# A change to a kernel

A Trainium2 kernel in raw Bass. Each change is traced through the code before it is run; then its result is given, and at the end why.

## The inputs

From the reference program:

~~~python
kernel_name = 'mk_gnn_resnorm_d1_gnn_r8_823984'
_drawn_inputs = setup_inputs
def setup_inputs(seed: int=0):
    np.random.seed(seed)
    _w = jnp.asarray
    def _rec_inputs():
        import jax
        import jax.numpy as jnp
        _gk = jax.random.key(seed)
        x = -0.000202 + 1 * jax.random.normal(jax.random.fold_in(_gk, 1), (6250, 128), jnp.float32)
        src = jax.random.randint(jax.random.fold_in(_gk, 2), (100000,), 0, 6250, jnp.int32)
        dst = jax.random.randint(jax.random.fold_in(_gk, 3), (100000,), 0, 6250, jnp.int32)
        _o = jnp.argsort(dst, stable=True)
        src = src[_o]
        dst = dst[_o]
        edge_attr_128 = -8.16379e-05 + 0.999858 * jax.random.normal(jax.random.fold_in(_gk, 12), (100000, 128), jnp.float32)
        return (x, src, dst, edge_attr_128)
    x, src, dst, edge_attr_128 = _rec_inputs()
    def _L0_gnn_setup():
        import jax, jax.numpy as jnp
        import numpy as np
        N_NODES = 6250
        N_EDGES = 100000
        D = 128
        RRELU_SLOPE = (1.0 / 8.0 + 1.0 / 3.0) / 2.0
        def _layer(h, edge_feats, src, dst, deg, iso, Wn, Ws, Wi, num_nodes):
            msg = (h[src] + edge_feats) @ Wn.T
            agg = jax.ops.segment_sum(msg, dst, num_segments=num_nodes)
            agg = agg / jnp.maximum(deg, 1.0)[:, None]
            self_msg = jnp.where(iso[:, None], h @ Wi.T, h @ Ws.T)
            x = agg + self_msg
            return jnp.where(x >= 0, x, RRELU_SLOPE * x)
        key = jax.random.key(seed)
        ks = jax.random.split(key, 10)
        s = 1.0 / np.sqrt(D)
        return {'node_feats': jax.random.normal(ks[0], (N_NODES, D), dtype=jnp.float32), 'edge_feats': jax.random.normal(ks[1], (N_EDGES, D), dtype=jnp.float32), 'src': jax.random.randint(ks[2], (N_EDGES,), 0, N_NODES, dtype=jnp.int32), 'dst': jax.random.randint(ks[3], (N_EDGES,), 0, N_NODES, dtype=jnp.int32), 'Wn0': jax.random.uniform(ks[4], (D, D), jnp.float32, -s, s), 'Ws0': jax.random.uniform(ks[5], (D, D), jnp.float32, -s, s), 'Wi0': jax.random.uniform(ks[6], (D, D), jnp.float32, -s, s), 'Wn1': jax.random.uniform(ks[7], (D, D), jnp.float32, -s, s), 'Ws1': jax.random.uniform(ks[8], (D, D), jnp.float32, -s, s), 'Wi1': jax.random.uniform(ks[9], (D, D), jnp.float32, -s, s)}
    _L0_gnn_all = _L0_gnn_setup()
    _L0_gnn_in = {k: v for k, v in _L0_gnn_all.items() if k in ('Wn0', 'Ws0', 'Wi0', 'Wn1', 'Ws1', 'Wi1')}
    del _L0_gnn_all
    return {'x': x, 'src': src, 'dst': dst, 'edge_attr_128': edge_attr_128, 'L0_gnn_Wn0': _L0_gnn_in['Wn0'], 'L0_gnn_Ws0': _L0_gnn_in['Ws0'], 'L0_gnn_Wi0': _L0_gnn_in['Wi0'], 'L0_gnn_Wn1': _L0_gnn_in['Wn1'], 'L0_gnn_Ws1': _L0_gnn_in['Ws1'], 'L0_gnn_Wi1': _L0_gnn_in['Wi1']}
def setup_inputs(seed=0):
    import zlib
    import numpy as np
    out = dict(_drawn_inputs(seed))
    spreads = {}
    factors = {}
    for name, (base, spread) in spreads.items():
        noise = np.random.default_rng([zlib.crc32(name.encode()), seed]).standard_normal(out[name].shape)
        drawn = base * np.exp(spread * noise) if base else spread * noise
        out[name] = jnp.asarray(drawn.astype(out[name].dtype))
    for name, factor in factors.items():
        out[name] = (out[name] * factor).astype(out[name].dtype)
    return out
~~~

## The kernel

This version passes the check below. Parts that the changes do not touch are left out, as marked.

~~~python
import concourse.bass as bass
from concourse import mybir
from contextlib import ExitStack
def plan_layer0(kept, used, beats, buffers, per_chunk, tiles, tiles_per_beat, head):
    plain = [g for g in kept if g not in used]
    jobs, first = [], list(used)
    while first or plain:
        for some, count in ((first, 2), (plain, 1)):
            jobs += some[:count]
            del some[:count]
    total = len(jobs) * per_chunk
    builds, pieces, built = [], [], 0
    build_beat, done_beat = {}, {}
    waiting = [j for j, g in enumerate(jobs) if g in used]
    k, tile = 0, 0
    while built < total or waiting:
        now = []
        while len(now) < 4 and built < min(total, head + (k + 1) * (total - head) // beats):
            j = built // per_chunk
            if j >= buffers and jobs[j - buffers] in used and done_beat.get(j - buffers, k) >= k:
                break
            now.append(built)
# ... lines 23 to 38 left out
def gnn_resnorm_kernel(nc, x_rows, x_cols, src, dst, edges, wn0, ws0, wi0, wn1, ws1, wi1, out):
    f32, i32 = mybir.dt.float32, mybir.dt.int32
    bf16, f16 = mybir.dt.bfloat16, mybir.dt.float16
    ALU, ACT, AX = mybir.AluOpType, mybir.ActivationFunctionType, mybir.AxisListType
    EPS = 1e-5
    SLOPE = (1.0 / 8.0 + 1.0 / 3.0) / 2.0
    P = 128
    D = x_rows.shape[1]
    N = out.shape[0]
    TILES = -(-N // P)
    COLS = x_rows.shape[0]
    TRIO = 3 * P
    TRIOS = COLS // TRIO
    CHUNKS = src.shape[1]
    SUB = 4
    WINDOWS = CHUNKS // SUB
    GC = 16
    GW = GC // SUB
    GROUPS = CHUNKS // GC
    STEPS = GROUPS // 3
    W = 40
    CW = 13
    UP = 7
    SPAN = 144
    CLEAN = 24
    PARTS = 3
    CUT = 7
    CUTS = TILES // CUT
    FEATS = 5
    ROWS = 5
    HOT = 4
    CODES = CW * TILES
    BANKS = 3
    BUFFERS = 3
    AHEAD = 6
    TW = 64
    GENERAL = 2 * SUB
    TRIED = COLS // TW
    ROUNDS = CHUNKS // GENERAL
    assert GROUPS == 3 * STEPS + 1 and TRIOS == STEPS + 1 and TILES % CUT == 0
    assert COLS == TRIOS * TRIO and CHUNKS % GENERAL == 0 and N + P + SPAN <= COLS
    EDGES = 100000
    assert CHUNKS == -(-EDGES // (GC * P)) * GC
    REAL_CHUNKS = -(-EDGES // P)
    KEEPABLE = [g for g in range(3 * STEPS) if g % 3 != 2]
    KEPT = [g for g in KEEPABLE if g not in (40,)]
    USED = sorted([g for g in KEPT if g % 3 == 0] + [7, 19, 31, 43])
    JOBS, BUILDS, MULTIPLIED, BUILT_BEAT, DONE_BEAT = plan_layer0(KEPT, USED, 188, BUFFERS, GC, TILES, 5.6, 8)
    USED_JOBS = [j for j, g in enumerate(JOBS) if g in USED]
    FIRST_COL = {g: i * GC for i, g in enumerate(KEEPABLE)}
    COUNTED = len(KEEPABLE) * GC
    LAST_MULTIPLY = max(DONE_BEAT.values())
    ORDER0 = [(3 * u + i, j) for u in range(STEPS) for j in range(GW) for i in range(3)]
    ORDER0 += [(GROUPS - 1, j) for j in range(GW)]
    RAW = ROWS
    SPLIT_RATE = 0.4
    ORDER1 = [(g, j) for g in range(GROUPS) if g not in KEPT for j in range(GW)]
    GATHERED = [n for n, (g, j) in enumerate(ORDER0) if g not in USED]
    GATHERED += [WINDOWS + n for n in range(len(ORDER1))]
    GATHER_OF = {n: r for r, n in enumerate(GATHERED)}
    PIECES = len(KEPT) * CUTS
    SPREAD = len(ORDER1) - GW
    PIECES1 = [min(PIECES, k * PIECES // SPREAD) for k in range(len(ORDER1) + 1)]
    READY = [[], []]
# ... lines 103 to 111 left out
    SLOW = {"inputs": 0, "degrees": 1, "invert": 2, "products": 3, "activate": 4, "parts": 5, "last_part": 6,
            "turn": 5, "keep": 6, "keep_turned": 7}
    FAST = {"inputs": 0, "degrees": 1, "invert": 1, "products": 2, "activate": 2, "parts": 3, "last_part": 3,
            "turn": 3, "keep": 3, "keep_turned": 4}
    STAGE = {(0, name, READY[0][u] + (FAST if u >= TRIOS - 2 else SLOW)[name]): u
             for u in range(TRIOS) for name in SLOW}
    LATER = {"inputs": -2, "self": -1, "products": 1, "activate": 2, "normalize": 3}
    STAGE.update({(1, name, max(READY[1][u] + after, 0)): u for u in range(TRIOS) for name, after in LATER.items()})
    assert len(STAGE) == TRIOS * (len(SLOW) + len(LATER))
    BEATS = [max(READY[0][-1] + 6, len(BUILDS)), READY[1][-1] + 5]
# ... lines 122 to 127 left out
    SPLIT_OF = {k: i for i, k in enumerate(SPLIT)}
    x_parts_rows = nc.dram_tensor("x_parts_rows", (P + TILES * P, PARTS * D), bf16, kind="Internal").ap()
    h_parts_rows = nc.dram_tensor("h_parts_rows", (P + TILES * P, PARTS * D), bf16, kind="Internal").ap()
    counts_kept = nc.dram_tensor("counts_kept", (len(KEEPABLE), P, TILES * SPAN), bf16, kind="Internal").ap()
    h_cols = nc.dram_tensor("h_cols", (P, COLS), f32, kind="Internal").ap()
    ctx = ExitStack()
    with ctx:
        def sb(name, shape, dt=f32):
            return ctx.enter_context(nc.sbuf_tensor(name, shape, dt))
        def sem(name):
            return ctx.enter_context(nc.semaphore(name))
        SUM, DEG = range(2)
        sums = sb("sums", [P, 2, COLS])
        h_parts = sb("h_parts", [P, TILES, PARTS, D], bf16)
        counts = sb("counts", [P, BUFFERS, TILES, SPAN], bf16)
        tables = counts[:, :, :, :].rearrange("p b t s -> p (b t s)").bitcast(f32)
        TABLES = tables.shape[1] // CHUNKS
# ... lines 145 to 150 left out
        idx = sb("idx", [P, CHUNKS], i32)
# ... lines 152 to 154 left out
        before = sb("before", [P, COUNTED])
# ... lines 156 to 167 left out
        rows = sb("rows", [P, ROWS * SUB, PARTS * D], bf16)
# ... lines 169 to 196 left out
        def bank(name, n=1):
            return ctx.enter_context(nc.psum_tensor(name, [P, n, 512], f32))
        ps_win = [bank(f"ps_win{i}") for i in range(2)]
        ps_count = bank("ps_count", BANKS)
        ps_dense = bank("ps_dense")
        ps_node = bank("ps_node")
        ps_self = bank("ps_self")
        HALF = CHUNKS // 2
# ... lines 205 to 208 left out
        setup_step = sem("setup_step")
# ... lines 210 to 220 left out
        rows_gathered = [sem(f"rows_gathered{j}") for j in range(ROWS)]
# ... lines 222 to 267 left out
        def upper(t):
            if len(t.shape) == 2:
                return t.bitcast(bf16).rearrange("p (d two) -> p d two", two=2)[:, :, 1]
            return t.bitcast(bf16).rearrange("p c (d two) -> p c d two", two=2)[:, :, :, 1]
        def lower(t):
            return t.bitcast(bf16).rearrange("p c (d two) -> p c d two", two=2)[:, :, :, 0]
        def raw_rows(i):
            return rows[:, i, :].bitcast(f32)[:, 0:D]
        def at(v, n=1):
            return bass.ds(v, n)
        def zero(v):
            return isinstance(v, int) and v == 0
        def load_flag(engine):
            return nc.values_load(general[0:1, 0:1], engines=(engine,), min_val=0, max_val=1)
        def by_tile(t):
            return t.rearrange("(t p) d -> p t d", p=P)
        def of_kept(t):
            return t[:, 0:STEPS * 3 * GC].rearrange("p (s c) -> p s c", c=3 * GC)[:, :, 0:2 * GC]
        def steps(t):
            return t[:, :].rearrange("p (s c) -> p s c", c=2 * GC)
        def chunk_of(n):
            g, j = (ORDER0 + ORDER1)[n]
            return g * GC + SUB * j
        def chunks_in(n):
            return min(SUB, REAL_CHUNKS - chunk_of(n))
        def rows_of(r):
            return 16 * sum(chunks_in(GATHERED[i]) for i in range(r % ROWS, r + 1, ROWS))
        def dense_bank(nth):
            if nth < len(USED):
                return ps_dense[:, 0, 0:SPAN]
            return ps_count[:, (nth - len(USED)) % BANKS, 0:SPAN]
        def real(u):
            return 3 if u < TRIOS - 1 else TILES + 1 - 3 * u
        def trio_cols(u):
            return at(u * TRIO, real(u) * P)
        def by_row(t):
            return t.rearrange("p (t d) -> p t d", d=D)
        @block.sync
        def _(sp):
            def load_weights(layer):
                if layer:
                    sp.wait_ge(self_out, TRIOS)
                    sp.wait_ge(node_out, TRIOS)
                for k, w in enumerate(((wn0, ws0, wi0), (wn1, ws1, wi1))[layer]):
                    sp.dma_start(wts[:, k, :], w[:, :]).then_inc(wts_loaded, 16)
            def load_feats(chunk, slot):
                sp.dma_start(feats[:, SUB * slot:SUB * (slot + 1), :],
                             edges[:, at(chunk, SUB), :]).then_inc(feats_loaded[slot], 16)
            sp.dma_start(src_raw.bitcast(i32), src[:, :]).then_inc(src_loaded, 16)
            sp.dma_start(dst_raw.bitcast(i32), dst[:, :]).then_inc(dst_loaded, 16)
# ... lines 318 to 320 left out
            load_weights(0)
            sp.wait_ge(setup_step, setup_marks["zeros"])
            sp.dma_start(x_parts_rows[0:P, :], zeros[:, 0:PARTS * D // 2].bitcast(bf16)).then_inc(x_parts_stored, 16)
            for i in range(CUTS):
# ... lines 325 to 333 left out
            def load_h(layer, u):
                n = layer * TRIOS + u
                if n:
                    sp.wait_ge(self_out, n)
                sp.dma_start(h_in[:, 0:real(u) * P], (x_cols, h_cols)[layer][:, trio_cols(u)]).then_inc(h_loaded, 16)
            def load_x(layer, u):
                n = layer * TRIOS + u
                if n:
                    sp.wait_ge(x_taken, n)
                sp.dma_start(by_row(x_trio[:, 0:real(u) * D]), by_tile(x_rows[trio_cols(u), :])).then_inc(x_loaded, 16)
            def store_counts(j):
                sp.wait_ge(piece_kept, 2 * GC * (j + 1))
                sp.dma_start(counts_kept[FIRST_COL[JOBS[j]] // GC, :, :],
                             counts[:, j % BUFFERS, :, :].rearrange("p t s -> p (t s)")
                             ).then_inc(counts_stored[j % BUFFERS], 16)
            def load_parts(i):
                r = slice(P + P * CUT * i, P + P * CUT * (i + 1))
                sp.wait_ge(group_multiplied, len(USED))
                sp.wait_ge(parts_stored, 16 * min(-(-r.stop // TRIO), TRIOS))
                sp.dma_start(h_parts[:, CUT * i:CUT * (i + 1), :, :].rearrange("p t k d -> p t (k d)"),
                             by_tile(h_parts_rows[r, :])).then_inc(parts_loaded[i], 16)
            def load_counts(q):
                i, cut = divmod(q, CUTS)
                if q == 0:
                    sp.wait_ge(group_multiplied, len(USED))
                    for b in range(BUFFERS):
                        sp.wait_ge(counts_stored[b], 16 * len(JOBS[b::BUFFERS]))
                if q >= BUFFERS * CUTS:
                    sp.wait_ge(cut_multiplied, q - BUFFERS * CUTS + 1)
                t = slice(CUT * cut, CUT * (cut + 1))
                sp.dma_start(counts[:, i % BUFFERS, t, :].rearrange("p t s -> p (t s)"),
                             counts_kept[FIRST_COL[KEPT[i]] // GC, :, CUT * cut * SPAN:CUT * (cut + 1) * SPAN]
                             ).then_inc(counts_loaded[q % (BUFFERS * CUTS)], 16)
# ... lines 367 to 407 left out
        def _(pool):
# ... lines 409 to 414 left out
            nc.gpsimd.iota(lanes[:, :], [[1, P]], base=0, channel_multiplier=-1,
                           allow_small_or_imprecise_dtypes=True).then_inc(iotas_made, 1)
            nc.gpsimd.memset(sums[:, SUM, 0:10 * TRIO], 0.0).then_inc(sums_zeroed, 1)
            def gather(table, indices, slot, count=SUB):
                pool.sem_inc(pool_step, 1)
                for c in range(count):
                    nc.gpsimd.indirect_dma_start(
                        rows[:, SUB * slot + c, :], None, table[:, :],
                        bass.IndirectOffsetOnAxis(ap=indices[:, c:c + 1], axis=0)).then_inc(rows_gathered[slot], 16)
            def stored(layer):
                if layer == 0:
                    pool.wait_ge(x_parts_stored, 16 * (CUTS + 1))
                else:
                    pool.wait_ge(parts_stored, 16 * TRIOS)
            pool.wait_ge(setup_step, setup_marks["idx"])
            for r, n in enumerate(GATHERED[:RAW]):
                for c in range(SUB):
                    nc.gpsimd.indirect_dma_start(
                        raw_rows(SUB * r + c), None, x_rows[:, :],
                        bass.IndirectOffsetOnAxis(ap=idx[:, chunk_of(n) + c:chunk_of(n) + c + 1], axis=0)
                    ).then_inc(rows_gathered[r], 16)
            pool.wait_ge(setup_done, 1)
            flag = load_flag(mybir.EngineType.Pool)
            with pool.If(flag == 0):
                for r, n in enumerate(GATHERED):
                    if r < RAW:
                        continue
                    layer = int(n >= WINDOWS)
                    if r == RAW or (layer and GATHERED[r - 1] < WINDOWS):
                        stored(layer)
                    if r >= ROWS:
                        pool.wait_ge(window_summed, GATHERED[r - ROWS] + 1)
                    chunk = chunk_of(n)
                    gather((x_parts_rows, h_parts_rows)[layer], idx[:, chunk:chunk + SUB], r % ROWS, chunks_in(n))
            with pool.Else():
                for j in range(ROWS):
                    pool.wait_ge(rows_gathered[j], 16 * SUB)
                for layer, table in enumerate((x_parts_rows, h_parts_rows)):
                    stored(layer)
# ... lines 454 to 458 left out
        def _(dve):
            def setup(ins):
                ins.then_inc(setup_step, 1)
                done[0] += 1
                return done[0]
# ... lines 464 to 471 left out
            assert setup(nc.vector.tensor_scalar(idx[:, :], src_i, float(P), None, ALU.add)) == setup_marks["idx"]
            dve.wait_ge(dst_loaded, 16)
            n_dst = setup(nc.vector.tensor_scalar(dst_f, dst_raw.bitcast(i32), float(N), None, ALU.min))
            setup_marks["bases"] = n_dst
            dve.wait_ge(setup_step, n_dst)
            bases = dst_f[0:1, :]
            setup(nc.vector.tensor_scalar(base_i[:, :], bases.rearrange("p (k c) -> p k c", c=SUB)[:, :, 0],
# ... lines 479 to 485 left out
            for i in range(CUTS + 1):
                if i < CUTS:
                    t = slice(CUT * i, CUT * (i + 1))
                    dve.wait_ge(x_part[0], i + 1)
                    nc.vector.tensor_tensor(x_stage[i], x_stage[i], h_parts[:, t, 0, :],
                                            ALU.subtract).then_inc(x_rest, 1)
                if i:
                    t = slice(CUT * (i - 1), CUT * i)
                    dve.wait_ge(x_part[1], i)
                    nc.vector.tensor_tensor(h_parts[:, t, 2, :], x_stage[i - 1], h_parts[:, t, 1, :],
                                            ALU.subtract).then_inc(x_part[2], 1)
            grouped = bases[:, 0:3 * STEPS * GC].rearrange("p (g c) -> p g c", c=GC)
            offsets = lane_of[0:1, 0:3 * STEPS * GC]
            by_group = offsets.rearrange("p (g c) -> p g c", c=GC)
            n_off = setup(nc.vector.tensor_tensor(
                by_group, grouped, grouped[:, :, 0:1].to_broadcast([1, 3 * STEPS, GC]), ALU.subtract))
            stride = tile_of[0:1, 0:3 * STEPS * GC]
            n = setup(nc.vector.tensor_tensor(stride, bases[:, 1:3 * STEPS * GC + 1], bases[:, 0:3 * STEPS * GC],
                                              ALU.subtract))
            wrong = row_ab[0:1, :]
            place = [0]
            def part(count):
                place[0] += count
                return wrong[:, place[0] - count:place[0]]
            dve.wait_ge(setup_step, n)
            setup(nc.vector.tensor_copy(steps(offset_i), of_kept(offsets)))
            kept = part(COUNTED).rearrange("p (s c) -> p s c", c=2 * GC)
            setup(nc.vector.tensor_scalar(kept, of_kept(stride), float(1 - CW), None, ALU.add))
            kept = part(COUNTED).rearrange("p (s c) -> p s c", c=2 * GC)
            setup(nc.vector.tensor_scalar(kept, of_kept(stride), -1.0, 1.0, ALU.mult, ALU.add))
            last = by_group[:, :, GC - 1]
            setup(nc.vector.tensor_scalar(part(3 * STEPS), last, float(CW - SPAN), None, ALU.add))
            setup(nc.vector.tensor_scalar(part(3 * STEPS), last, -1.0, float(SPAN - CLEAN - CW), ALU.mult, ALU.add))
            firsts = bases.rearrange("p (k c) -> p k c", c=SUB)[:, :, 0]
            ahead = part(WINDOWS)
            n = setup(nc.vector.tensor_tensor(ahead[:, 0:WINDOWS - 1], firsts[:, 1:WINDOWS], firsts[:, 0:WINDOWS - 1],
                                              ALU.subtract))
            n = setup(nc.vector.tensor_scalar(ahead[:, WINDOWS - 1:WINDOWS], firsts[:, WINDOWS - 1:WINDOWS],
                                              -1.0, float(N), ALU.mult, ALU.add))
            dve.wait_ge(setup_step, n)
            setup(nc.vector.tensor_scalar(ahead, ahead, float(1 - W), None, ALU.add))
            dve.wait_ge(iotas_made, 4)
            n = setup(nc.vector.tensor_tensor(part(GROUPS), first_dst[:, :],
                                              bases.rearrange("p (g c) -> p g c", c=GC)[:, :, 0], ALU.subtract))
            dve.wait_ge(setup_step, n)
            n_row = setup(nc.vector.reduce_max(bad[0:1, 1:2], wrong[:, 0:place[0]], AX.X))
            setup(nc.vector.tensor_single_scalar(ident[:, :], lanes[:, :], 0.0, ALU.is_equal))
            dve.wait_ge(bases_spread, 1)
            for b in range(2):
                c = slice(HALF * b, HALF * (b + 1))
                spread = ps_count[:, b, 0:HALF]
                of_window = spread.rearrange("p (k c) -> p k c", c=SUB)[:, :, 0:1].to_broadcast([P, HALF // SUB, SUB])
# ... lines 538 to 542 left out
            n = setup(nc.vector.tensor_tensor(below[:, HALF:], dst_f[:, HALF - 1:CHUNKS - 1], ps_count[:, 1, 0:HALF],
                                              ALU.subtract))
            dve.wait_ge(setup_step, n)
            n = setup(nc.vector.reduce_max(bad[:, 0:1], below[:, 1:], AX.X))
            n = setup(nc.vector.tensor_reduce(rel_w[:, 0:1], above, AX.X, ALU.min))
            dve.wait_ge(setup_step, n)
            n = setup(nc.vector.scalar_tensor_tensor(bad[:, 0:1], rel_w[:, 0:1], -1.0, bad[:, 0:1], ALU.mult, ALU.max))
            dve.wait_ge(setup_step, n)
            n = setup(nc.vector.tensor_tensor(bad[0:1, 0:1], bad[0:1, 0:1], bad[0:1, 1:2], ALU.max))
            dve.wait_ge(setup_step, n)
            setup_marks["bad"] = setup(nc.vector.tensor_single_scalar(bad[:, 0:1], bad[:, 0:1], 0.0, ALU.is_gt))
            low = dst_raw.bitcast(i32)
            high = row_a.bitcast(i32)
            setup(nc.vector.tensor_single_scalar(low, src_i, P - 1, ALU.bitwise_and))
            n = setup(nc.vector.tensor_single_scalar(high, src_i, 7, ALU.logical_shift_right))
            dve.wait_ge(setup_step, n)
            setup(nc.vector.tensor_copy(steps(lane), of_kept(low)))
            n = setup(nc.vector.tensor_copy(tile_of, high))
            dve.wait_ge(setup_step, n)
            setup(nc.vector.scalar_tensor_tensor(steps(code), of_kept(above), float(TILES), of_kept(tile_of),
                                                 ALU.mult, ALU.add))
# ... lines 564 to 567 left out
            n = setup(nc.vector.memset(steps(before)[:, :, 0:1], float(P)))
            dve.wait_ge(setup_step, n)
            dve.wait_ge(x_part[2], CUTS)
            dve.wait_ge(bad_counted, 1)
            nc.vector.tensor_scalar(general[0:1, 0:1], ps_node[0:1, 0, 256:257], 1.0, None, ALU.min).then_inc(setup_done, 1)
            def make_onehot(n):
                g, j = (ORDER0 + ORDER1)[n]
                if n >= HOT:
                    dve.wait_ge(window_summed, n - HOT + 1)
                chunk = g * GC + SUB * j
                h = SUB * (n % HOT)
                nc.vector.tensor_tensor(onehot[:, h:h + SUB, :],
                                        column[:, 0:W].unsqueeze(1).to_broadcast([P, SUB, W]),
                                        rel[:, chunk:chunk + SUB].unsqueeze(2).to_broadcast([P, SUB, W]),
                                        ALU.is_equal).then_inc(onehot_ready, 1)
            def split_feats(k):
                i = SPLIT_OF[k]
                f = feats[:, SUB * (k % FEATS):SUB * (k % FEATS + 1), :]
                rest = feats_rest[:, SUB * (i % 2):SUB * (i % 2 + 1), :]
                dve.wait_ge(feats_loaded[k % FEATS], 16 * (k // FEATS + 1))
                if i >= 2:
                    dve.wait_ge(window_summed, SPLIT[i - 2] + 1)
                nc.vector.tensor_tensor(rest, f, upper(f), ALU.subtract).then_inc(feats_rest_made, 1)
                dve.wait_ge(feats_rest_made, i + 1)
                nc.vector.tensor_tensor(lower(f), rest, upper(rest), ALU.subtract).then_inc(feats_split, 1)
            def make_codes(n):
                if n >= AHEAD:
# ... lines 595 to 606 left out
            def load_columns(table, first, count):
                return nc.values_load_multi_w_load_instructions(
                    table[0:1, first:first + count], (mybir.EngineType.DVE,), min_val=P, max_val=COLS - SPAN,
                    skip_runtime_bounds_check_because="the setup keeps the bases within the columns")[1]
            def add_window(layer, what, col, ps, w):
                s = sums[:, what, at(col, w)]
                p = ps[:, 0, 0:2 * w].rearrange("p (k w) -> p k w", w=w)[:, what, :]
                return nc.vector.tensor_tensor(s, s, p, ALU.add)
            def what_of(layer):
                return slice(SUM, SUM + 1) if layer else slice(SUM, DEG + 1)
            def take_window(layer, n, col, added):
                dve.wait_ge(window_summed, n + 1)
                if n:
                    dve.wait_ge(window_added, n)
                if added:
                    dve.wait_ge(dense_added, added)
                add_window(layer, what_of(layer), col, ps_win[n % 2], W).then_inc(window_added, 1)
            def take_dense(g, windows, added):
                col = load_columns(base_i, GW * g, 1)[0]
                if windows:
                    dve.wait_ge(window_added, windows)
                if added:
                    dve.wait_ge(dense_added, added)
                s = sums[:, SUM, at(col, SPAN)]
                nc.vector.tensor_tensor(s, s, dense_bank(added), ALU.add).then_inc(dense_added, 1)
            def node_inputs(layer, u):
                n = layer * TRIOS + u
                c = slice(0, real(u) * P)
                if n:
                    dve.wait_ge(self_out, n)
                dve.wait_ge(h_loaded, 16 * (n + 1))
                nc.vector.scalar_tensor_tensor(h_con[:, c], sums[:, DEG, trio_cols(u)], 0.0, h_in[:, c],
                                               ALU.is_gt, ALU.mult).then_inc(h_split, 1)
                dve.wait_ge(h_split, n + 1)
                nc.vector.tensor_tensor(h_in[:, c], h_in[:, c], h_con[:, c], ALU.subtract).then_inc(node_in, 1)
            def invert(u):
                dve.wait_ge(deg_turned, u + 1)
                inv = deg_inv[:, at(u), :]
                nc.vector.tensor_scalar_max(inv, ps_self[:, 0, TRIO:TRIO + 3], 1.0).then_inc(deg_clamped, 1)
                dve.wait_ge(deg_clamped, u + 1)
                nc.vector.reciprocal(inv, inv).then_inc(deg_inverted, 1)
            def activate(layer, u):
# ... lines 649 to 656 left out
                for t in range(real(u)):
                    d = slice(t * D, (t + 1) * D)
                    nc.vector.scalar_tensor_tensor(total[:, d], ps_node[:, 0, d], deg_inv[:, u, t:t + 1],
                                                   self_sums[:, d], ALU.mult, ALU.add).then_inc(total_made, 1)
                if layer == 0 and u:
                    dve.wait_ge(h_turned, u)
# ... lines 663 to 668 left out
            def total_count(n):
                return sum(real(i % TRIOS) for i in range(n + 1))
            def cut_h(u):
                c = slice(0, real(u) * D)
                dve.wait_ge(h_made, u + 1)
                dve.wait_ge(x_loaded, 16 * (u + 1))
                if u:
                    dve.wait_ge(part_copied, 2 * u)
                nc.vector.tensor_tensor(h_diff[:, c], h_row[:, c], x_trio[:, c], ALU.subtract).then_inc(x_taken, 1)
                dve.wait_ge(x_taken, u + 1)
                if u:
                    dve.wait_ge(last_part_made, u)
                nc.vector.tensor_tensor(h_rest[:, c], h_diff[:, c], upper(h_diff[:, c]),
                                        ALU.subtract).then_inc(h_rest_made, 1)
            def last_part(u):
                c = slice(0, real(u) * D)
                dve.wait_ge(h_rest_made, u + 1)
                if u:
                    dve.wait_ge(parts_stored, 16 * u)
                nc.vector.tensor_tensor(row_parts[:, 0:real(u), 2, :], by_row(h_rest[:, c]),
                                        by_row(upper(h_rest[:, c])), ALU.subtract).then_inc(last_part_made, 1)
            def statistics(u):
                c = slice(0, real(u) * D)
# ... lines 692 to 695 left out
                else:
                    dve.wait_ge(out_stored, 16 * u)
                nc.vector.tensor_tensor(res[:, c], h_row[:, c], x_trio[:, c], ALU.add).then_inc(x_taken, 1)
                dve.wait_ge(x_taken, TRIOS + u + 1)
                for t in range(real(u)):
# ... lines 701 to 705 left out
            def normalize(u):
                dve.wait_ge(std_made, u + 1)
                nc.vector.reciprocal(rstd[:, :], std[:, :]).then_inc(rstd_made, 1)
                dve.wait_ge(rstd_made, u + 1)
                dve.wait_ge(mv_made, total_count(u))
                for t in range(real(u)):
                    r = res[:, t * D:(t + 1) * D]
                    nc.vector.tensor_scalar(r, r, mv[:, t, 0:1], rstd[:, t:t + 1],
                                            ALU.subtract, ALU.mult).then_inc(y_made, 1)
            def node_stage0(beat):
                if (0, "last_part", beat) in STAGE and (0, "parts", beat) not in STAGE:
# ... lines 717 to 727 left out
            def node_stage1(beat):
                if (1, "activate", beat) in STAGE:
                    activate(1, STAGE[1, "activate", beat])
                    statistics(STAGE[1, "activate", beat])
                if (1, "normalize", beat) in STAGE:
                    normalize(STAGE[1, "normalize", beat])
                if (1, "inputs", beat) in STAGE:
                    node_inputs(1, STAGE[1, "inputs", beat])
# ... lines 736 to 768 left out
            def layer1():
# ... lines 770 to 774 left out
                for k in range(1, BEATS[1]):
# ... lines 776 to 786 left out
                    if k in READY[1]:
                        dve.wait_ge(window_added, WINDOWS + min(k, len(ORDER1)))
                        dve.wait_ge(dense_added, len(USED) + added)
                        dve.sem_inc(sums_ready, 1)
                    node_stage1(k)
                assert added == len(KEPT)
            def node_trio(layer, u):
                node_inputs(layer, u)
                if layer == 0:
                    invert(u)
                activate(layer, u)
                if layer == 0:
                    cut_h(u)
                    last_part(u)
                else:
                    statistics(u)
                    normalize(u)
# ... lines 804 to 845 left out
            def clear_sums(t):
                act.wait_ge(setup_step, setup_marks["zeros"])
                nc.scalar.copy(t.rearrange("p (k w) -> p k w", w=TRIO),
                               zeros[:, :].unsqueeze(1).to_broadcast([P, t.shape[1] // TRIO, TRIO])
                               ).then_inc(sums_zeroed, 1)
# ... lines 851 to 862 left out
            def load_offsets(g):
                return nc.values_load_multi_w_load_instructions(
                    offset_i[0:1, FIRST_COL[g]:FIRST_COL[g] + GC], (mybir.EngineType.Activation,), min_val=0,
                    max_val=SPAN - CW,
                    skip_runtime_bounds_check_because="the setup keeps the offsets within the span")[1]
            def begin_job(j):
                b = j % BUFFERS
                if j >= BUFFERS:
                    act.wait_ge(counts_stored[b], 16 * (j // BUFFERS))
                    if JOBS[j - BUFFERS] in USED:
                        act.wait_ge(group_multiplied, USED_JOBS.index(j - BUFFERS) + 1)
                end = counts[:, b, :, SPAN - CLEAN:].bitcast(f32)
                nc.scalar.copy(end, zeros[:, 0:CLEAN // 2].unsqueeze(1).to_broadcast([P, TILES, CLEAN // 2]))
            def keep_chunk(n, offset):
                j = n // GC
                for h, (first, count) in enumerate(((UP, CW - UP), (0, UP))):
                    q = 2 * n + h
                    act.wait_ge(piece_counted, q + 1)
                    if q > 1:
                        act.wait_ge(piece_kept, q - 1)
                    nc.scalar.copy(counts[:, j % BUFFERS, :, at(offset + first, count)],
                                   ps_count[:, q % BANKS, 0:count * TILES].rearrange("p (r t) -> p t r", t=TILES)
                                   ).then_inc(piece_kept, 1)
            def keep_self(layer, u):
                n = layer * TRIOS + u
                c = slice(0, real(u) * D)
                act.wait_ge(self_out, n + 1)
                if n:
                    act.wait_ge(h_made, n)
                nc.scalar.copy(self_sums[:, c], ps_self[:, 0, c]).then_inc(self_kept, 1)
            def keep_h(u):
                c = slice(0, real(u) * D)
                act.wait_ge(x_taken, u + 1)
                if u:
                    act.wait_ge(parts_stored, 16 * u)
                nc.scalar.copy(row_parts[:, 0:real(u), 0, :], by_row(upper(h_diff[:, c]))).then_inc(part_copied, 1)
                act.wait_ge(h_rest_made, u + 1)
                nc.scalar.copy(row_parts[:, 0:real(u), 1, :], by_row(upper(h_rest[:, c]))).then_inc(part_copied, 1)
                act.wait_ge(part_copied, 2 * (u + 1))
                act.wait_ge(last_part_made, u + 1)
                act.dma_start(by_tile(h_parts_rows[trio_cols(u), :]),
                              row_parts[:, 0:real(u), :, :].rearrange("p t k d -> p t (k d)")).then_inc(parts_stored, 16)
            def keep_turned(u):
                c = slice(0, real(u) * P)
                act.wait_ge(h_turned, u + 1)
                if u:
                    act.wait_ge(turned_stored, 16 * u)
                nc.scalar.copy(turned[:, c], ps_node[:, 0, c]).then_inc(turned_kept, 1)
                act.wait_ge(turned_kept, u + 1)
                act.dma_start(h_cols[:, trio_cols(u)], turned[:, c]).then_inc(turned_stored, 16)
            def root(u):
                act.wait_ge(mv_made, sum(real(i) for i in range(u + 1)))
                nc.scalar.activation(std[:, :], mv[:, :, 1], ACT.Sqrt, bias=eps[:, :]).then_inc(std_made, 1)
            def store(u, first=0, full=3, tail=0):
                act.wait_ge(y_made, sum(real(i) for i in range(u + 1)))
                act.dma_start(by_tile(out[at(u * TRIO - P + first * P, (full - first) * P), :]),
                              res[:, first * D:full * D].rearrange("p (t d) -> p t d", d=D)).then_inc(out_stored, 16)
                if tail:
                    act.dma_start(out[N - tail:N, :], res[0:tail, full * D:(full + 1) * D]).then_inc(out_stored, 16)
            def store_any(u):
                if zero(u):
                    store(u, first=1)
                elif isinstance(u, int) and u == TRIOS - 1:
                    store(u, full=1, tail=N % P)
                else:
                    store(u)
            def load_next(u):
                if u:
                    act.wait_ge(self_out, TRIOS + u)
                act.dma_start(h_in[:, 0:real(u) * P], h_cols[:, trio_cols(u)]).then_inc(h_loaded, 16)
            def load_next_x(u):
                act.wait_ge(x_taken, TRIOS + u)
                act.dma_start(by_row(x_trio[:, 0:real(u) * D]), by_tile(x_rows[trio_cols(u), :])).then_inc(x_loaded, 16)
# ... lines 936 to 964 left out
            def node_trio(layer, u):
                keep_self(layer, u)
                if layer == 0:
                    keep_h(u)
                    keep_turned(u)
                else:
                    root(u)
                    store_any(u)
# ... lines 973 to 983 left out
        def _(pe):
            pe.wait_ge(setup_step, setup_marks["bases"])
            for b in range(2):
                spread = nc.tensor.matmul(ps_count[:, b, 0:HALF], ones[0:1, :], dst_f[0:1, HALF * b:HALF * (b + 1)],
                                          start=True, stop=True)
            spread.then_inc(bases_spread, 1)
            pe.wait_ge(setup_step, setup_marks["bad"])
            nc.tensor.matmul(ps_node[0:1, 0, 256:257], bad[:, 0:1], ones[:, 0:1],
                             start=True, stop=True).then_inc(bad_counted, 1)
            def sum_chunk(layer, ps, r, f, hot, w, gathered, first, final, rest=None, raw=False):
                lefts = []
                if layer == 0 and rest is None:
# ... lines 996 to 1008 left out
            def sum_degrees(ps, right, w, n):
                for c in range(n):
                    last = nc.tensor.matmul(ps[:, 0, DEG * w:(DEG + 1) * w], ones16[:, :], upper(right[:, c, :]),
                                            start=c == 0, stop=c == n - 1)
                return last
            def begin_window(layer, n):
                pe.wait_ge(onehot_ready, n + 1)
                if layer == 0:
                    pe.wait_ge(feats_loaded[n % FEATS], 16 * (n // FEATS + 1))
                    if n in SPLIT_OF:
                        pe.wait_ge(feats_split, SPLIT_OF[n] + 1)
                if n in GATHER_OF:
                    r = GATHER_OF[n]
                    pe.wait_ge(rows_gathered[r % ROWS], rows_of(r))
                if n >= 2:
                    pe.wait_ge(window_added, n - 1)
            def window_chunk(layer, n, c):
                r = GATHER_OF.get(n, 0)
                last = sum_chunk(layer, ps_win[n % 2], SUB * (r % ROWS) + c, SUB * (n % FEATS) + c,
                                 onehot[:, SUB * (n % HOT) + c, :], W, n in GATHER_OF, c == 0, c == chunks_in(n) - 1,
                                 SUB * (SPLIT_OF[n] % 2) + c if n in SPLIT_OF else None,
                                 n in GATHERED[:RAW])
                if c == chunks_in(n) - 1:
                    if layer == 0:
                        last = sum_degrees(ps_win[n % 2], onehot[:, SUB * (n % HOT):SUB * (n % HOT + 1), :], W, c + 1)
                    last.then_inc(window_summed, 1)
            def count_piece(q):
                n, h = divmod(q, 2)
                c = n % GC
                first, count = ((UP, CW - UP), (0, UP))[h]
                if h == 0:
                    pe.wait_ge(codes_ready, n + 1)
                if q >= BANKS:
                    pe.wait_ge(piece_kept, q - BANKS + 1)
                ps = ps_count[:, q % BANKS, :]
                add = h == 1 and c > 0
                last = nc.tensor.matmul(ps[:, 0:count * TILES], is_lane[:, n % (AHEAD + 1), :],
                                        is_code[:, n % AHEAD, first * TILES:(first + count) * TILES],
                                        start=True, stop=not add)
                if add:
                    last = nc.tensor.matmul(ps[:, 0:TILES], is_lane[:, (n - 1) % (AHEAD + 1), :],
                                            is_before[:, (n // 4) % 3, n % 4, :], start=False, stop=True)
                last.then_inc(piece_counted, 1)
            def multiply(b, bank, t0, t1):
                for t in range(t0, t1):
                    for k in range(PARTS):
                        last = nc.tensor.matmul(bank, h_parts[:, t, k, :], counts[:, b, t, :],
                                                start=(t == 0 and k == 0), stop=(t == TILES - 1 and k == PARTS - 1))
                return last
            def multiply_counted(j, t):
                nth = USED_JOBS.index(j)
                if t == 0:
                    pe.wait_ge(piece_kept, 2 * GC * (j + 1))
                    if nth:
                        pe.wait_ge(dense_added, nth)
                last = multiply(j % BUFFERS, dense_bank(nth), t, t + 1)
                if t == TILES - 1:
                    last.then_inc(group_multiplied, 1)
            def multiply_kept(q):
                i, cut = divmod(q, CUTS)
                nth = len(USED) + i
                pe.wait_ge(counts_loaded[q % (BUFFERS * CUTS)], 16 * (q // (BUFFERS * CUTS) + 1))
                if i == 0:
                    pe.wait_ge(parts_loaded[cut], 16)
                if q == 0:
                    pe.wait_ge(piece_kept, 2 * GC * len(JOBS))
                if cut == 0 and i >= BANKS:
                    pe.wait_ge(dense_added, nth - BANKS + 1)
                multiply(i % BUFFERS, dense_bank(nth), CUT * cut, CUT * (cut + 1)).then_inc(cut_multiplied, 1)
            def turn_degrees(u):
                if not zero(u):
                    pe.wait_ge(h_made, u)
                pe.wait_ge(h_split, u + 1)
                for t in range(3):
                    last = nc.tensor.matmul(ps_self[:, 0, TRIO + t:TRIO + t + 1],
                                            sums[0:1, DEG, at(u * TRIO + t * P, P)], ones[0:1, 0:1],
                                            start=True, stop=True)
                last.then_inc(deg_turned, 1)
            def self_products(layer, u):
                n = layer * TRIOS + u
# ... lines 1089 to 1095 left out
                for t in range(real(u)):
                    for k, left in ((1, h_con), (2, h_in)):
                        last = nc.tensor.matmul(ps_self[:, 0, t * D:(t + 1) * D], left[:, t * P:(t + 1) * P],
                                                wts[:, k, :], start=k == 1, stop=k == 2)
                last.then_inc(self_out, 1)
            def sum_products(layer, u):
                n = layer * TRIOS + u
                if n:
                    pe.wait_ge(h_made, n)
                    pe.wait_ge(turned_kept, u if layer == 0 else TRIOS)
                if layer:
                    pe.wait_ge(sums_ready, u + 1)
                for t in range(real(u)):
                    last = nc.tensor.matmul(ps_node[:, 0, t * D:(t + 1) * D], sums[:, SUM, at(u * TRIO + t * P, P)],
                                            wts[:, 0, :], start=True, stop=True)
                last.then_inc(node_out, 1)
            def turn(u):
                pe.wait_ge(h_made, u + 1)
                if not zero(u):
                    pe.wait_ge(turned_kept, u)
                for t in range(real(u)):
                    last = nc.tensor.transpose(ps_node[:, 0, t * P:(t + 1) * P],
                                               h_row[:, t * D:(t + 1) * D], ident[:, :])
                last.then_inc(h_turned, 1)
            def node_early0(beat):
                if (0, "degrees", beat) in STAGE:
                    turn_degrees(STAGE[0, "degrees", beat])
                if (0, "products", beat) in STAGE:
                    self_products(0, STAGE[0, "products", beat])
                    sum_products(0, STAGE[0, "products", beat])
            def node_late(beat):
                if (0, "turn", beat) in STAGE:
                    turn(STAGE[0, "turn", beat])
# ... lines 1129 to 1169 left out
            def tried_round(layer, r):
                for j in range(2):
                    if layer == 0:
                        pe.wait_ge(feats_loaded[j], 16 * (r + 2))
                    pe.wait_ge(rows_gathered[j], 16 * SUB * (layer * ROUNDS + r + 2))
                pe.sem_inc(pe_step, 1)
                with pe.Fori(0, TRIED) as w:
# ... lines 1177 to 1181 left out
                    if layer == 0:
                        last = sum_degrees(ps_win[0], tried, TW, GENERAL)
                    last.then_inc(window_summed, 1)
            pe.wait_ge(setup_done, 1)
            flag = load_flag(mybir.EngineType.PE)
# ... lines 1187 to 1200 left out
_ORDER = ["x_rows", "x_cols", "src", "dst", "edges", "wn0", "ws0", "wi0", "wn1", "ws1", "wi1"]
def kernel(**inputs):
# ... lines 1203 to 1209 left out
    P, GROUP = 128, 2048
    n, e = x.shape[0], src.shape[0]
    before, after, e_pad = P, -(n + P) % (3 * P), -e % GROUP
# ... lines 1213 to 1225 left out
    for name in _ORDER:
        a = _np.ascontiguousarray(lay[name])
        arrays[f"in_{name}_dram"] = a
        args.append(nc.dram_tensor(f"in_{name}_dram", a.shape, _mybir.dt.from_np(a.dtype), kind="ExternalInput").ap())
    args.append(nc.dram_tensor("out_0_dram", x.shape, _mybir.dt.float32, kind="ExternalOutput").ap())
# ... lines 1231 to 1234 left out
~~~

## The check

Each version is built for the chip and then run in the instruction-level simulator with its race detector on. The run must end, and the outputs must be finite and agree with the reference within bounds. A version can fail by a data race, a semaphore race, a deadlock, NaN or inf, wrong values, a read of memory that it has not written, or a refusal by the build. The simulator fills memory that was never written with NaN and refuses most reads of bytes that still belong to an earlier tile.

## Change 1, to the kernel above

~~~diff
--- before.py
+++ after.py
@@ -431,8 +431,8 @@
                 for c in range(SUB):
                     nc.gpsimd.indirect_dma_start(
                         raw_rows(SUB * r + c), None, x_rows[:, :],
-                        bass.IndirectOffsetOnAxis(ap=idx[:, chunk_of(n) + c:chunk_of(n) + c + 1], axis=0)
-                    ).then_inc(rows_gathered[r], 16)
+                        bass.IndirectOffsetOnAxis(ap=idx[:, chunk_of(n) + c:chunk_of(n) + c + 1], axis=0),
+                        compute_op=ALU.add).then_inc(rows_gathered[r], 16)
             pool.wait_ge(setup_done, 1)
             flag = load_flag(mybir.EngineType.Pool)
             with pool.If(flag == 0):
~~~

### Trace

1. There is one hunk, in the Pool block's first gather loop (`for r, n in enumerate(GATHERED[:RAW])`). The call `nc.gpsimd.indirect_dma_start(raw_rows(SUB * r + c), None, x_rows[:, :], ...)` gains `compute_op=ALU.add`. It touches the SBUF buffer `rows` through `raw_rows`, reads `x_rows` and `idx`, and increments `rows_gathered[r]` by 16 as before. No shape, index, wait or PSUM bank is altered. The other gather helper, `gather(table, indices, slot, count)`, keeps its plain copy.

2. Operand legality. Source and destination are both f32: `raw_rows(i)` is `rows[:, i, :].bitcast(f32)[:, 0:D]`, 128 f32 values, 512 of the 768 bytes of a row of 384 bf16. The queue is gpsimd, and the Trainium skill's DMA page ties per-element accumulate during a DMA to SWDGE, issued from GpSimd. No cast is involved. `ALU` is bound at the top of the kernel and is in scope. Nothing printed gives a refusal.

3. The trips by hand. `CHUNKS` is 49 * 16 = 784, so `GROUPS` = 49 and `STEPS` = 16. `ORDER0` begins (0,0), (1,0), (2,0), (0,1), (1,1), (2,1), (0,2), (1,2). Group 0 is in `USED`, since it is a multiple of 3 and kept; groups 1 and 2 are not. So `GATHERED[:5]` is n = 1, 2, 4, 5, 7, with first chunks 16, 32, 20, 36, 24. The first trip r = 0, n = 1 writes rows 0..3 from idx columns 16..19; the middle trip r = 2, n = 4 writes rows 8..11 from columns 20..23; the last, r = 4, n = 7, writes rows 16..19 from columns 24..27. All 20 rows of `rows` are used, each once.

4. Semaphore counts. Each `rows_gathered[r]` gets 4 * 16 = 64. `rows_of(0)` is 16 * `chunks_in(1)` = 64, so the PE wait `pe.wait_ge(rows_gathered[r % ROWS], rows_of(r))` is met exactly as before. No deadlock follows from the change, and no increment is moved.

5. Do two accumulates meet on one destination? The skill warns that an accumulate reads its destination and writes later, and that another write in between is lost. The 20 DMAs name disjoint rows of `rows`, and within one DMA each partition is named once; repeated indices fall on the source side, which is harmless. The next writer of slot 0 is the plain gather for r = 5, behind `pool.wait_ge(window_summed, GATHERED[r - ROWS] + 1)`, hence after PE consumed slot 0, which itself waited for 64. No race closes on these bytes.

6. What does the accumulate read? With `ALU.add` the destination becomes old + gathered. The old bytes are those of `rows`, allocated by `rows = sb("rows", [P, ROWS * SUB, PARTS * D], bf16)`. Who writes them before this loop? On the Pool queue, ahead of it, printed lines are the iota on `lanes`, the memset of `sums[:, SUM, 0:10 * TRIO]`, and `pool.wait_ge(setup_step, setup_marks["idx"])`. That wait orders the DVE steps up to the one making `idx`. The printed setup writes `idx`, `dst_f`, `x_stage`, `h_parts`, `lane_of`, `row_ab` and others, none under the name `rows`. The printed writers of `rows` are this loop and `gather`, which runs later.

7. Could a left-out line clear `rows`? A plain gather needed no such clearing, because it overwrote all 512 bytes PE reads in raw form. No printed wait orders such a clear with the loop either, beyond the `idx` mark. The verdict rests on the printed lines: the old value is unwritten memory, filled with NaN.

8. Following the value: NaN + x is NaN in all 20 raw rows. `begin_window(0, 1)` passes at 64, and `window_chunk` calls `sum_chunk` with `raw` true for `n in GATHERED[:RAW]`; its body is partly left out, but it takes those rows as an operand into `ps_win[1]`. NaN times a zero one-hot entry is still NaN, so the window taken by `take_window` into `sums[:, SUM, ...]` is NaN, and from there `sum_products`, `activate` and the output rows. The later plain gathers do not mend it.

9. Weighing: legality, counts and ordering close. The one fault is certain on every schedule: an add onto `rows` that nothing printed initialises. Because unwritten memory is filled with NaN, the likely first report is a non-finite value, at the accumulate or in the first raw window; being named an unwritten read is the near alternative. The forecast is NaN.

Verdict before the run: it produces NaN or inf (chance of passing: 5 in 100).

### Result

The version read memory that it had not written, or went out of bounds.

~~~text
RuntimeError: Attempt to read data for sbuf tensor rows (id: 26) accessed memory that's uninitialized
~~~

## Trying a fix

Step 6 found this fault: the message's sbuf tensor `rows` (id 26), read while uninitialized, is the old value that `compute_op=ALU.add` fetches from `raw_rows(SUB * r + c)`. The repair tried here supplies zeros in those f32 columns before the adds, with a completed-write wait between.

~~~diff
--- before.py
+++ after.py
@@ -220,4 +220,5 @@
         onehot_ready = sem("onehot_ready")
         rows_gathered = [sem(f"rows_gathered{j}") for j in range(ROWS)]
+        rows_cleared = sem("rows_cleared")
         feats_loaded = [sem(f"feats_loaded{j}") for j in range(FEATS)]
         feats_rest_made = sem("feats_rest_made")
@@ -428,4 +429,6 @@
                     pool.wait_ge(parts_stored, 16 * TRIOS)
             pool.wait_ge(setup_step, setup_marks["idx"])
+            nc.gpsimd.memset(rows[:, :, :].bitcast(f32)[:, :, 0:D], 0.0).then_inc(rows_cleared, 1)
+            pool.wait_ge(rows_cleared, 1)
             for r, n in enumerate(GATHERED[:RAW]):
                 for c in range(SUB):
~~~

The memset covers exactly the 20 destinations of 128 f32 values, and the wait for `rows_cleared` orders it before all 20 adds, so each add gives 0 + x. It stands after the `idx` wait, where the plain gathers were already safe. The counts of `rows_gathered` stay 64, and no buffer grows. The remaining risks are one more semaphore and how the simulator treats an accumulating gather, which the first fault may have hidden. Both look small. Chance of passing: 88 in 100.

The patched version passed the check.

The run confirms that zeros in the 20 raw rows, completed before the adds, suffice; the patched version was not run on a chip. This cures the fault and keeps `compute_op=ALU.add`, though onto zero the add only reproduces x. It gives up the gathers' start straight after the `idx` wait: all 20 now follow one memset. `gather` is still a plain copy and needs no mending. The memset and its wait were tested together only.

## Why change 1 failed

The deciding rule combines the Trainium skill's DMA page (an accumulate reads its destination and writes it later), the code (no printed writer of `rows` ahead of the loop) and the check's refusal of unwritten memory. Before the change these lines were plain copies, which overwrite the destination and never read it.

A chip would be harmed too: whatever `rows` held would be added to the gathered x rows that feed the raw windows, unless it happened to be zero. That is not run.

The trace in hindsight. The cause was right, but the forecast named NaN and the run ended at an unwritten read. Step 6 decided it.

Step 9 is false in "the likely first report is a non-finite value": the run stopped at the read, which the step named only as "the near alternative". Step 8's chain into `ps_win[1]` and the output was therefore not run.

The counts hold: windows 1, 2, 4, 5, 7, 64 per semaphore, 512 of 768 bytes. Step 7's "all 512 bytes PE reads in raw form" and step 8's operand use rested on the partly left-out `sum_chunk`. Step 7's doubt whether an unseen line clears `rows` is settled: the result shows uninitialized data there, and the patched version, which adds such a clear, passes.

To carry over. When a DMA gains an accumulate op, treat its destination as a read and find who writes those bytes first; where that destination is unwritten SBUF, as here, forecast the refused read ahead of any NaN further down.
